# A change to a kernel

A Trainium2 kernel in raw Bass. Each change is traced through the code before it is run; then its result is given, and at the end why.

## The inputs

The reference program's inputs, by name, type and shape:

~~~text
x: float32 [4, 512, 256]
ctx_1024: float32 [4, 64, 256]
L0_attn_lambdas: float32 [6, 1, 1, 256]
L0_attn_k_A: float32 [256, 64]
L0_attn_k_B: float32 [64, 256]
L0_attn_g_A: float32 [256, 128]
L0_attn_g_B: float32 [128, 256]
L0_attn_w_A: float32 [256, 64]
L0_attn_w_B: float32 [64, 256]
L0_attn_w_miu: float32 [1, 1, 256]
L0_attn_a_A: float32 [256, 64]
L0_attn_a_B: float32 [64, 256]
L0_attn_a_time: float32 [1, 1, 256]
L0_attn_x_A: float32 [256, 192]
L0_attn_x_B: float32 [6, 32, 256]
L0_attn_x_miu: float32 [1, 1, 256]
L0_attn_x_time: float32 [4, 64]
L0_attn_gn_gamma: float32 [256]
L0_attn_gn_beta: float32 [256]
L0_attn_rW: float32 [256, 256]
L0_attn_kW: float32 [256, 256]
L0_attn_vW: float32 [256, 256]
L0_attn_oW: float32 [256, 256]
L0_xattn_Wq: float32 [16, 256, 16]
L0_xattn_bq: float32 [16, 16]
L0_xattn_Wk: float32 [16, 256, 16]
L0_xattn_bk: float32 [16, 16]
L0_xattn_Wv: float32 [16, 256, 16]
L0_xattn_bv: float32 [16, 16]
L0_xattn_Wo: float32 [256, 256]
L0_xattn_bo: float32 [256]
L0_ffn_Wg: float32 [256, 8]
L0_ffn_bg: float32 [8]
L0_ffn_W1: float32 [8, 256, 1024]
L0_ffn_W2: float32 [8, 256, 1024]
L0_ffn_W3: float32 [8, 1024, 256]
L1_attn_in_proj_w: float32 [4, 256, 1024]
L1_attn_conv_w: float32 [4, 512, 4]
L1_attn_conv_b: float32 [4, 512]
L1_attn_x_proj_w: float32 [4, 512, 48]
L1_attn_dt_proj_w: float32 [4, 16, 512]
L1_attn_dt_proj_b: float32 [4, 512]
L1_attn_A_log: float32 [4, 512, 16]
L1_attn_D: float32 [4, 512]
L1_attn_out_proj_w: float32 [4, 512, 256]
L1_attn_ln_w: float32 [4, 256]
L1_attn_ln_b: float32 [4, 256]
L1_xattn_fm_w: float32 [16, 16]
L1_xattn_fm_b: float32 [16]
L1_xattn_fc_w: float32 [256, 512]
L1_xattn_fc_b: float32 [256]
L1_ffn_ln1_g: float32 [256]
L1_ffn_ln1_b: float32 [256]
L1_ffn_w1: float32 [1024, 256]
L1_ffn_b1: float32 [1024]
L1_ffn_ln2_g: float32 [1024]
L1_ffn_ln2_b: float32 [1024]
L1_ffn_w2: float32 [256, 1024]
L1_ffn_b2: float32 [256]
~~~

## The kernel

This version passes the check below. Parts that the changes do not touch are left out, as marked.

~~~python
from contextlib import ExitStack
import numpy as np
import concourse.bass as bass
from concourse import mybir
F32 = mybir.dt.float32
BF16 = mybir.dt.bfloat16
U32 = mybir.dt.uint32
I32 = mybir.dt.int32
ALU = mybir.AluOpType
ACT = mybir.ActivationFunctionType
AX = mybir.AxisListType
ds, ts = bass.ds, bass.ts
P = 128
B, T, D = 4, 512, 256
TOK = B * T
NT = TOK // P
TPB = T // P
DC = D // P
LN_EPS = 1e-5
class Steps:
    def __init__(self, sem, names, before=0):
        self.sem, self.names, self.next, self.before = sem, names.split(), 0, before
# ... lines 23 to 27 left out
    def at(self, name, turn=0):
        return self.sem, (turn + self.before) * len(self.names) + self.names.index(name) + 2
    def done(self, turn=0):
# ... lines 31 to 34 left out
    def sb(name, shape, dt=F32):
        return ctx.enter_context(nc.sbuf_tensor(name, shape, dt))
    def pb(name, shape, dt=F32):
        return ctx.enter_context(nc.psum_tensor(name, shape, dt))
    def sem(name):
        return ctx.enter_context(nc.semaphore(name))
# ... lines 41 to 44 left out
def begin(eng, *steps):
    for s in steps:
        eng.sem_inc(s.sem, 1 + s.before * len(s.names))
def full(t):
    return t[tuple(slice(None) for _ in t.shape)]
# ... lines 50 to 52 left out
    sb, pb, sem = memory(nc, ctx)
    m = Shared()
    m.x = sb("x", [P, NT, D])
    m.ident = sb("ident", [P, P])
# ... lines 57 to 72 left out
    sb, pb, sem = memory(nc, ctx)
# ... lines 74 to 82 left out
    at = np.arange(width)
# ... lines 84 to 133 left out
LN_VECTOR, LN_SCALAR = "lnstats lnmean lneps lnrstd lnout", "lnsqrt"
class ln_buffers:
    def __init__(self, sb, name, n):
        self.n = n
        self.stats, self.mv = sb(f"{name}_stats", [P, n, 6]), sb(f"{name}_mv", [P, n, 2])
        self.sd, self.rstd = sb(f"{name}_sd", [P, n]), sb(f"{name}_rstd", [P, n])
def ln_vector(nc, v, m, dve, act, turn, ln, src, dst, eps=LN_EPS, pre="ln"):
    ln_statistics(nc, v, m, dve, turn, ln, src, eps, pre)
    ln_normalise(nc, v, dve, act, turn, ln, src, dst, pre)
def ln_statistics(nc, v, m, dve, turn, ln, src, eps=LN_EPS, pre="ln"):
# ... lines 144 to 153 left out
def ln_normalise(nc, v, dve, act, turn, ln, src, dst, pre="ln"):
# ... lines 155 to 160 left out
def ln_scalar(nc, a, dve, act, turn, ln, pre="ln"):
    a.wait_ge(*dve.at(pre + "eps", turn))
    nc.scalar.activation(ln.sd[:, :], ln.sd[:, :], ACT.Sqrt).then_inc(*act(pre + "sqrt"))
# ... lines 164 to 176 left out
def rwkv_features(nc, g, m):
    with ExitStack() as ctx:
        sb, pb, sem = memory(nc, ctx)
# ... lines 180 to 189 left out
        xs = sb("rf_xs", [P, TPB, D])
        xT = sb("rf_xT", [P, DC, T + 1])
# ... lines 192 to 203 left out
        bank = [pb(f"rf_p{i}", [P, 512]) for i in range(8)]
        weights_in, x_staged = sem("rf_weights_in"), sem("rf_x_staged")
        zeroed = sem("rf_zeroed")
        signal = lambda name, steps: Steps(sem(f"rf_{name}"), steps, 2)
# ... lines 208 to 274 left out
                    nc.vector.scalar_tensor_tensor(wide(yw), wide(yw), 0.0, wide(e1), ALU.max, ALU.add).then_inc(*dve_t("sp"))
# ... lines 276 to 487 left out
def rwkv_scan(nc, g, m):
# ... lines 489 to 492 left out
    with ExitStack() as ctx:
        sb, pb, sem = memory(nc, ctx)
# ... lines 495 to 508 left out
        S = sb("rs_S", [P, NCH + 1, DC, N1])
# ... lines 510 to 515 left out
        bank = [pb(f"rs_p{i}", [P, 512]) for i in range(8)]
# ... lines 517 to 520 left out
        signal = lambda name, steps: Steps(sem(f"rs_{name}"), steps, 1)
        each = lambda name: " ".join(f"{name}{h}" for h in heads) + " "
# ... lines 523 to 527 left out
        dvf, acf = signal("vector_f", "cum dif left right base end"), signal("scalar_f", "ep em")
        pes, dvs, acs = signal("tensor_s", "s0 s1 s2 s3 y"), signal("vector_s", "s0 s1 s2 s3 carry"), signal("scalar_s", "y")
# ... lines 530 to 541 left out
        with nc.Block() as block:
# ... lines 543 to 705 left out
            def _(t):
# ... lines 707 to 735 left out
                def body(it, state=True):
# ... lines 737 to 775 left out
                    for q in range(NCH):
                        s = slice(CH * q, CH * q + CH)
                        for h in heads:
                            hp, po = half[h]
                            hc = slice(h * N1, (h + 1) * N1)
# ... lines 781 to 801 left out
        sb, pb, sem = memory(nc, ctx)
# ... lines 803 to 805 left out
        gn, ln = ln_buffers(sb, "ro_gn", NG), ln_buffers(sb, "ro_ln", TPB)
# ... lines 807 to 809 left out
        bank = [pb(f"ro_p{i}", [P, 512]) for i in range(4)]
        weights_in = sem("ro_weights_in")
        signal = lambda name, steps: Steps(sem(f"ro_{name}"), steps, 1)
# ... lines 813 to 896 left out
HC = H2 // DC
def cross_attention(nc, g, m):
    UN = TPB * DC
    NPAIR = HC // 2
    NE = 4
    LAG = 3
    with ExitStack() as ctx:
        sb, pb, sem = memory(nc, ctx)
# ... lines 905 to 912 left out
        xs = sb("ca_xs", [P, TPB, D])
        xT, qT = sb("ca_xT", [P, DC, T]), sb("ca_qT", [P, DC, T])
# ... lines 915 to 918 left out
        mx, sm = sb("ca_mx", [P, NE, HC]), sb("ca_sm", [P, NE, HC])
        E, A = sb("ca_E", [P, NE, HC, SK]), sb("ca_A", [P, NE, HC, SK])
        aT = sb("ca_aT", [P, DC, NPAIR, T])
        oT = sb("ca_oT", [P, DC, T])
        ln = ln_buffers(sb, "ca_ln", TPB)
        bank = [pb(f"ca_p{i}", [P, 512]) for i in range(8)]
        context_in, weights_in = sem("ca_context_in"), sem("ca_weights_in")
        us = range(UN)
        signal = lambda name, steps: Steps(sem(f"ca_{name}"), steps, 1)
# ... lines 928 to 952 left out
                    nc.gpsimd.tensor_copy(xs[:, :, :], m.x[:, ds(TPB * b, TPB), :]).then_inc(*pool_h("xs"))
# ... lines 954 to 984 left out
                    def at(u):
                        a.wait_ge(*pe_u.at(f"at{u}", b))
                        tl, c = u // DC, u % DC
                        nc.scalar.activation(aT[:, c, :, tl * P:(tl + 1) * P], bank[6 + u % 2][:, :].rearrange("p (j n) -> p j n", j=NPAIR), ACT.Copy).then_inc(*act_u(f"at{u}"))
# ... lines 989 to 1089 left out
                    def at(u):
                        t.wait_ge(*pool_u.at(f"nm{u}", b))
                        if u == 0:
                            t.wait_ge(*dve_t.at("res", b - 1))
                        if u >= 2:
                            t.wait_ge(*act_u.at(f"at{u - 2}", b))
                        for j in range(NPAIR):
                            i = nc.tensor.transpose(bank[6 + u % 2][:, j * P:(j + 1) * P], A[:, u % NE, 2 * j:2 * j + 2, :].rearrange("p h s -> p (h s)"), m.ident[:, :])
                        i.then_inc(*pe_u(f"at{u}"))
# ... lines 1099 to 1137 left out
def expert_memory(nc, ctx, m):
    sb, pb, sem = memory(nc, ctx)
    m.rows_in = nc.dram_tensor("expert_rows", [SLOTS, D], F32, kind="Internal").ap()
    m.rows_out = nc.dram_tensor("expert_results", [SLOTS + 1, D], F32, kind="Internal").ap()
# ... lines 1142 to 1145 left out
    m.w_in = [sem(f"me_w_in{e}") for e in range(NE5)]
# ... lines 1147 to 1149 left out
def moe_route(nc, g, m):
    with ExitStack() as ctx:
        sb, pb, sem = memory(nc, ctx)
# ... lines 1153 to 1155 left out
        first = sb("mr_first", [P, E8, NT])
        expert = sb("mr_expert", [P, NT, E8])
        xs, xT = sb("mr_xs", [P, TPB, D]), sb("mr_xT", [P, DC, T])
# ... lines 1159 to 1163 left out
        before, seq = sb("mr_before", [P, E8, NT]), sb("mr_seq", [P, NT, E8])
        tot = sb("mr_tot", [P, E8, NT])
        pick = sb("mr_pick", [P, 2, NT, E8])
        pos, over, slot = sb("mr_pos", [P, 2, NT]), sb("mr_over", [P, 2, NT]), sb("mr_slot", [P, 2, NT])
        bank = [pb(f"mr_p{i}", [P, 512]) for i in range(4)]
# ... lines 1169 to 1174 left out
        act2 = Steps(sem("mr_scalar2"), "exp")
        dve2 = Steps(sem("mr_vector2"), "top topi topf hot label tot scan before seq pick pos over cap slot1 slot2 slot "
                     "idx diff one w1 w2")
        with nc.Block() as block:
# ... lines 1179 to 1194 left out
                    nc.gpsimd.tensor_copy(xs[:, :, :], m.x[:, ds(TPB * b, TPB), :]).then_inc(*pool("xs"))
# ... lines 1196 to 1225 left out
            def _(v):
# ... lines 1227 to 1229 left out
                tt, tsc = nc.vector.tensor_tensor, nc.vector.tensor_scalar
# ... lines 1231 to 1268 left out
                nc.vector.tensor_reduce(full(pos), full(pick), AX.X, ALU.add).then_inc(*dve2("pos"))
# ... lines 1270 to 1288 left out
def moe_experts(nc, g, m):
    NE, FC = NE5, FC5
    disp, outs, W12, W3, w_in = m.rows_in, m.rows_out, m.W12, m.W3, m.w_in
    TURNS = E8 // NE
    with ExitStack() as ctx:
        sb, pb, sem = memory(nc, ctx)
# ... lines 1295 to 1300 left out
        ln = ln_buffers(sb, "me_ln", TPB)
        bank = [pb(f"me_p{i}", [P, 512]) for i in range(8)]
# ... lines 1303 to 1309 left out
        dve2 = Steps(sem("me_vector2"), "y1 y2 " + LN_VECTOR)
        act2 = Steps(sem("me_scalar2"), LN_SCALAR)
        idx = lambda k, i: bass.IndirectOffsetOnAxis(ap=m.slot[:, k, i:i + 1], axis=0)
        with nc.Block() as block:
# ... lines 1314 to 1340 left out
            def _(a):
# ... lines 1342 to 1344 left out
                with a.Fori(0, TURNS) as i:
                    for e in es:
# ... lines 1347 to 1362 left out
                        nc.scalar.activation(oe[e][0:CT[2][1], 2, :], bank[7][0:CT[2][1], 0:D], ACT.Copy).then_inc(*act(f"o{e}"))
# ... lines 1364 to 1370 left out
            def _(v):
                begin(v, dve, dve2)
                with v.Fori(0, TURNS) as i:
# ... lines 1374 to 1379 left out
                v.wait_ge(*dve.turns(TURNS))
                stt = nc.vector.scalar_tensor_tensor
                for b in range(B):
# ... lines 1383 to 1390 left out
                    ln_vector(nc, v, m, dve2, act2, b, ln, x, x)
            @block.tensor
            def _(t):
                begin(t, pe)
                with t.Fori(0, TURNS) as i:
                    for e in es:
# ... lines 1397 to 1402 left out
                        for c in range(DC):
                            for q, (s0, n) in enumerate(CT):
                                s = nc.tensor.transpose(bank[c][:, s0:s0 + n], xe[e][0:n, q, c * P:(c + 1) * P], m.ident[0:n, 0:n])
                        s.then_inc(*pe(f"xT{e}"))
                        t.wait_ge(w_in[e], 48 * i + 48)
# ... lines 1408 to 1422 left out
        sb, pb, sem = memory(nc, ctx)
# ... lines 1424 to 1429 left out
NL6, DI, DSTATE, DCONV, DTR = 4, 512, 16, 4, 16
MC = DI // P
SPLIT = 8
SU, CU = DSTATE // SPLIT, 2
NBUF, NBC = 4, 3
def mamba(nc, g, m):
    TURNS = NL6 * B
    UN = SPLIT * MC // CU
    us = range(UN)
    assert MC == B
    with ExitStack() as ctx:
        sb, pb, sem = memory(nc, ctx)
        scratch = nc.dram_tensor("mamba_BC", [TURNS, 2 * DSTATE, T], F32, kind="Internal").ap()
        stash = nc.dram_tensor("mamba_x", [P, NT, D], F32, kind="Internal").ap()
        in_w, out_w = sb("mb_in_w", [P, DC, 2 * DI]), sb("mb_out_w", [P, MC, D])
        xp_w, dt_w = sb("mb_xp_w", [P, MC, DTR + 2 * DSTATE]), sb("mb_dt_w", [DTR, DI])
        convd, diagD = sb("mb_convd", [P, MC * DCONV, P]), sb("mb_diagD", [P, MC, P])
        colv = sb("mb_columns", [P, NL6 * MC, 2])
# ... lines 1448 to 1454 stand in the diff
        yg0, yg1 = sb("mb_yg0", [P, 2, CU, T]), sb("mb_yg1", [P, CU, T])
        poly, lnv = sb("mb_poly", [P, MC, T]), sb("mb_lnv", [P, MC, T])
        z = upad[:, :, DCONV - 1:]
        pr = sb("mb_pr", [DTR + 2 * DSTATE, T])
# ... lines 1459 to 1473 stand in the diff
        per = lambda *names: " ".join(f"{n}{k}{c}" for k in us for c in "ab" for n in names)
# ... lines 1475 to 1486 stand in the diff
        def sz(turn, c):
            return sz1[:, turn % 2, c - CU, :] if c >= CU else sz0[:, c, :]
        def yg(turn, c):
            return yg1[:, c - CU, :] if c >= CU else yg0[:, turn % 2, c, :]
        def buffer(k, it):
            return BC[(UN * it + k) % NBC]
        def layer(turn):
            return turn // B
        def tiles(turn, i=0, n=TPB):
            at = TPB * (turn % B) + i
            return m.x[:, at:at + n, :]
        def row(turn, i):
            return m.x[:, TPB * (turn % B) + i, :]
        def colj(j, c, k):
            return colv[:, MC * layer(j) + c, k:k + 1]
        with nc.Block() as block:
            @block.sync
            def _(sp):
                def input_weights(l):
                    sp.dma_start(full(in_w), g["L1_attn_in_proj_w"][l].rearrange("(c p) n -> p c n", p=P)).then_inc(iw_in, 16)
                    sp.dma_start(full(convd), g["mamba_taps"][l]).then_inc(cw_in, 16)
                def skips(l):
                    sp.dma_start(full(diagD), g["mamba_skips"][l]).then_inc(dd_in, 16)
                def feature_weights(l):
                    sp.dma_start(full(xp_w), g["L1_attn_x_proj_w"][l].rearrange("(c p) n -> p c n", p=P)).then_inc(w_in, 16)
                    sp.dma_start(full(dt_w), g["L1_attn_dt_proj_w"][l]).then_inc(w_in, 16)
                def tail_weights(l):
                    sp.dma_start(full(out_w), g["L1_attn_out_proj_w"][l].rearrange("(c p) n -> p c n", p=P)).then_inc(ow_in, 16)
                def affine_weights(l):
                    sp.dma_start(full(lnw), g["L1_attn_ln_w"][l:l + 1, :].rearrange("o n -> (o n)").partition_broadcast(P)).then_inc(lw_in, 16)
                    sp.dma_start(full(lnb), g["L1_attn_ln_b"][l:l + 1, :].rearrange("o n -> (o n)").partition_broadcast(P)).then_inc(lw_in, 16)
                def load_bc(k, it):
                    e = k % HALF
                    src = scratch[it:it + 1, :, :].rearrange("o (x n) t -> (o x) n t", x=2)[:, SU * e:SU * (e + 1), :].partition_broadcast(P)
                    sp.dma_start(full(buffer(k, it)), src).then_inc(bc_in[(UN * it + k) % NBC], 16)
                def store_bc(j):
                    sp.wait_ge(*acf.at("pr", j))
                    sp.dma_start(scratch[j:j + 1, :, :].rearrange("o n t -> (o n) t"), pr[DTR:, :]).then_inc(bc_out, 16)
                for dst, src in ((full(A), g["L1_attn_A_log"].rearrange("l (c p) n -> p (l c) n", p=P)),
                                 (full(colv), g["mamba_columns"])):
                    sp.dma_start(dst, src).then_inc(all_in, 16)
# ... lines 1528 to 1530 left out
                sp.dma_start(stash, full(m.x)).then_inc(stashed, 16)
                store_bc(0)
                sp.wait_ge(bc_out, 16)
                for k in range(NBC):
                    load_bc(k, 0)
                for it in range(TURNS):
                    j, l = it + 1, layer(it)
                    more, ending = j < TURNS, l + 1 < NL6
                    for k in range(NBC, UN):
                        kb, tb = before(k, it, NBC)
                        sp.wait_ge(*pos.at(f"hc{kb}b", tb))
# ... lines 1542 to 1545 left out
                        if k == 8 and it % B == 1:
                            sp.wait_ge(*pot.at("lb", B * l - 1))
# ... lines 1548 to 1550 left out
                        if k == 11 and it % B == 2 and ending:
                            sp.wait_ge(*ppf.at("d3", j))
                            feature_weights(l + 1)
                        if k == 13 and it % B == 2 and ending:
                            sp.wait_ge(*ppf.at("z3", j))
                            input_weights(l + 1)
                        if k == 13 and it % B == 3 and ending:
                            sp.wait_ge(*pps.at("D1", it))
                            skips(l + 1)
                    if more:
                        sp.wait_ge(bc_out, 16 * j + 16)
                        for k in range(NBC):
# ... lines 1563 to 1572 stand in the diff
            @block.gpsimd
# ... lines 1574 to 1580 stand in the diff
                def large_part(j):
# ... lines 1582 to 1588 stand in the diff
                    po.wait_ge(*pof.at("pl", j))
                    tt(delta[:, j % 2, :, :], full(lnv), full(poly), ALU.add).then_inc(*pof("dl"))
                def rate_input(j):
                    po.wait_ge(*pof.at("dl", j))
                    tt(full(poly), delta[:, j % 2, :, :], u[:, j % 2, :, :], ALU.mult).then_inc(*pof("du"))
                def affine(turn):
                    spread = lambda r: r[:, :].rearrange("p (o n) -> p o n", o=1).broadcast_to([P, TPB, D])
                    po.wait_ge(*dvt.at("lnrstd", turn))
                    for i in range(TPB):
                        s = nc.gpsimd.tensor_scalar(row(turn, i), row(turn, i), ln.mv[:, i, 0:1], ln.rstd[:, i:i + 1], ALU.subtract, ALU.mult)
                    s.then_inc(*pot("ln"))
                    po.wait_ge(lw_in, 32 * layer(turn) + 32)
                    po.wait_ge(*pot.at("ln", turn))
# ... lines 1602 to 1611 stand in the diff
                        for c, part in enumerate("ab"):
                            po.wait_ge(*dvs.at(f"sc{k}{part}", it))
                            hk = h[k % NBUF][:, c, :, :]
                            tt(hk, hk, buffer(k, it)[:, 1, :, :], ALU.mult).then_inc(*pos(f"hc{k}{part}"))
                        if it + 1 < TURNS and k == 10:
                            large_part(it + 1)
                        if it + 1 < TURNS and k == 11:
                            small_part(it + 1)
                        if it + 1 < TURNS and k == 12:
                            rate_sum(it + 1)
                        if it + 1 < TURNS and k == 13:
                            rate_input(it + 1)
# ... lines 1624 to 1638 stand in the diff
                        i = av(xT[:, c, :], bank[c][:, :], ACT.Copy)
                    i.then_inc(*acf("xT"))
                def copy_u(j, c):
                    if c == 0:
                        a.wait_ge(*pof.at("pl", j - 1))
                    a.wait_ge(*ppf.at(f"u{c}", j))
                    av(upad[:, c, DCONV - 1:], bank[c % 2][:, :], ACT.Copy).then_inc(*acf(f"u{c}"))
                def silu_u(j, c):
                    if c == 0:
                        a.wait_ge(*pps.at("D1", j - 2))
                        a.wait_ge(*pof.at("du", j - 2))
                    a.wait_ge(*ppf.at(f"v{c}", j))
                    av(u[:, j % 2, c, :], bank[c % 2][:, :], ACT.Silu, bias=colj(j, c, CB)).then_inc(*acf(f"v{c}"))
                def silu_z(j, c):
                    a.wait_ge(*(dvg.at("gate1", j - 2) if c >= CU else dvg.at("gate0", j - 1)))
                    a.wait_ge(*ppf.at(f"z{c}", j))
                    av(sz(j, c), bank[c % 2][:, :], ACT.Silu).then_inc(*acf(f"z{c}"))
                def copy_pr(j):
                    a.wait_ge(*ppf.at("pr", j))
                    a.wait_ge(bc_out, 16 * j)
                    av(pr[:, :], bank[0][0:DTR + 2 * DSTATE, :], ACT.Copy).then_inc(*acf("pr"))
                def softplus1(j, cs):
                    if cs[0] == 0:
                        a.wait_ge(*acs.at(f"dA{UN - 1}b", j - 2))
                        a.wait_ge(*pof.at("du", j - 2))
                    for c in cs:
                        a.wait_ge(*ppf.at(f"d{c}", j))
                        av(z[:, c, :], bank[1 - c % 2][:, :], ACT.Abs, bias=colj(j, c, DTB))
                        av(delta[:, j % 2, c, :], bank[1 - c % 2][:, :], ACT.Relu, bias=colj(j, c, DTB)).then_inc(*acf(f"d{c}"))
                def softplus2(j):
                    a.wait_ge(*acf.at("d3", j))
                    av(z, z, ACT.Exp, scale=-1.0).then_inc(*acf("ze"))
                    a.wait_ge(*acf.at("ze", j))
                    a.wait_ge(*pof.at("dl", j - 1))
                    av(full(lnv), z, ACT.Ln, bias=1.0).then_inc(*acf("ln"))
                    a.wait_ge(*acf.at("ln", j))
                    av(full(lnv), full(lnv), ACT.Relu, bias=shift[:, 0:1]).then_inc(*acf("mx"))
# ... lines 1676 to 1684 stand in the diff
                    for c, part in enumerate("ab"):
                        a.wait_ge(*dvs.at(f"bx{kb}{part}", tb))
                        av(du[c][:, :], poly[:, half * CU + c, :], ACT.Copy).then_inc(*acd(f"du{half}{part}"))
# ... lines 1688 to 1710 stand in the diff
                    for k in us:
                        e, half = k % HALF, k // HALF
                        if k == 0:
                            a.wait_ge(*pof.at("dl", it))
                        kb, tb = before(k, it, 2)
                        for c, part in enumerate("ab"):
                            a.wait_ge(*dvs.at(f"sc{kb}{part}", tb))
                            for s in range(SU):
                                mc, n = half * CU + c, e * SU + s
                                i = av(dA[k % 2][:, c, s, 1:], delta[:, it % 2, mc, 1:], ACT.Exp, scale=A[:, MC * layer(it) + mc, n:n + 1])
                            i.then_inc(*acs(f"dA{k}{part}"))
# ... lines 1722 to 1732 left out
                            copy_pr(j)
                        if more and k == 8:
                            softplus1(j, (0, 1))
                        if more and k == 9:
                            softplus1(j, (2, 3))
                            softplus2(j)
                        if more and k in (11, 12):
                            silu_z(j, 2 * k - 22)
# ... lines 1741 to 1752 stand in the diff
                flat = lambda t: t.rearrange("p s t -> p (s t)")
                begin(v, dvf, dvs, dvg, dvt, dve2)
                v.wait_ge(prepared, 2)
                nc.vector.memset(shift[:, 0:1], -float(np.log1p(SMALL)))
                nc.vector.memset(shift[:, 1:2], -(3.0 ** 0.5) / 4.0)
                nc.vector.memset(shift[:, 2:3], LN_EPS)
                nc.vector.memset(shift[:, 3:4], 13.0 / 16.0)
                tsc(full(A), full(A), -1.0, None, ALU.mult).then_inc(prepared, 1)
                v.wait_ge(prepared, 3)
                def clip(j):
                    v.wait_ge(*acf.at("ln", j))
                    tsc(z, z, SMALL, None, ALU.min).then_inc(*dvf("zs"))
                def gate(it, half):
                    v.wait_ge(*pps.at(f"y{HALF * half + HALF - 1}", it))
                    v.wait_ge(*ppt.at("out", it - 2))
                    v.wait_ge(*acf.at("z3", it))
                    for c in range(CU):
                        i = tt(yg(it, half * CU + c), ybank[c][:, :], sz(it, half * CU + c), ALU.mult)
                    i.then_inc(*dvg(f"gate{half}"))
                def residual(turn):
                    v.wait_ge(*ppt.at("out", turn))
                    v.wait_ge(stashed, 16)
                    for half in range(2):
                        xv = tiles(turn, 2 * half, 2)
                        i = tt(xv, bank[half][:, :].rearrange("p (t n) -> p t n", t=2), xv, ALU.add)
                    i.then_inc(*dvt("res"))
                    v.wait_ge(*dvt.at("res", turn))
                    v.wait_ge(*pot.at("ln", turn - 1))
                    for i in range(TPB):
                        s = nc.vector.bn_stats(ln.stats[:, i, :], row(turn, i))
                    s.then_inc(*dvt("lnstats"))
                    v.wait_ge(*dvt.at("lnstats", turn))
                    for i in range(TPB):
                        s = nc.vector.bn_aggr(ln.mv[:, i, :], ln.stats[:, i, :])
                    s.then_inc(*dvt("lnmean"))
# ... lines 1788 to 1794 stand in the diff
                    for k in us:
                        half = k // HALF
                        kb, tb = before(k, it, NBUF)
                        v.wait_ge(*pps.at(f"y{kb}", tb))
                        wait_bc(v, k, it)
                        for c, part in enumerate("ab"):
                            kp, tp = (k, it) if c else before(k, it, 1)
                            if k % HALF == 0:
                                v.wait_ge(*acd.at(f"du{half}{part}", it))
                            v.wait_ge(*dvs.at(f"sc{kp}{'ab'[1 - c]}", tp))
                            tt(full(bx), du[c][:, :].rearrange("p (o t) -> p o t", o=1).broadcast_to([P, SU, T]),
                               buffer(k, it)[:, 0, :, :], ALU.mult).then_inc(*dvs(f"bx{k}{part}"))
                            v.wait_ge(*dvs.at(f"bx{k}{part}", it))
                            v.wait_ge(*acs.at(f"dA{k}{part}", it))
                            nc.vector.tensor_tensor_scan(flat(h[k % NBUF][:, c, :, :]), flat(dA[k % 2][:, c, :, :]), flat(full(bx)), 0.0,
                                                         ALU.mult, ALU.add).then_inc(*dvs(f"sc{k}{part}"))
                        if it and k == 0:
                            gate(it - 1, 1)
                        if k == HALF:
                            gate(it, 0)
                        if more and k == 9:
                            clip(j)
                        if it and k == 13:
# ... lines 1818 to 1848 stand in the diff
                def u_part(j, c):
                    if c == 0:
                        t.wait_ge(iw_in, 16 * layer(j) + 16)
                    t.wait_ge(*acf.at(f"u{c - 2}" if c >= 2 else "xT", j))
                    inner(bank[c % 2], c * P).then_inc(*ppf(f"u{c}"))
                def conv_part(j, c):
                    if c == 0:
                        t.wait_ge(cw_in, 16 * layer(j) + 16)
                    t.wait_ge(*acf.at(f"v{c - 2}" if c >= 2 else "u3", j))
                    product(nc, bank[c % 2][:, :], [(convd[:, c * DCONV + k, :], upad[:, c, k:k + T]) for k in range(DCONV)]).then_inc(*ppf(f"v{c}"))
                def z_part(j, c):
                    t.wait_ge(*acf.at(f"z{c - 2}" if c >= 2 else "d3", j))
                    inner(bank[c % 2], DI + c * P).then_inc(*ppf(f"z{c}"))
                def projection(j):
                    t.wait_ge(*acf.at("v3", j))
                    t.wait_ge(w_in, 32 * layer(j) + 32)
                    product(nc, bank[0][0:DTR + 2 * DSTATE, :], [(xp_w[:, c, :], u[:, j % 2, c, :]) for c in range(MC)]).then_inc(*ppf("pr"))
                def rate(j, cs):
                    for c in cs:
                        t.wait_ge(*acf.at(f"d{c - 2}" if c >= 2 else "pr", j))
                        mm(bank[1 - c % 2][:, :], dt_w[:, c * P:(c + 1) * P], pr[0:DTR, :], start=True, stop=True).then_inc(*ppf(f"d{c}"))
                def out(turn, free):
                    t.wait_ge(*dvg.at("gate1", turn))
                    t.wait_ge(*free)
                    t.wait_ge(ow_in, 16 * layer(turn) + 16)
                    for q in range(TPB):
                        i = product(nc, bank[q // 2][:, (q % 2) * D:(q % 2 + 1) * D],
                                    [(yg(turn, c)[:, q * P:(q + 1) * P], out_w[:, c, :]) for c in range(MC)])
                    i.then_inc(*ppt("out"))
# ... lines 1878 to 1883 stand in the diff
                rate(0, range(MC))
                for c in range(MC):
                    z_part(0, c)
                x_part(1)
                for it in range(TURNS):
                    j = it + 1
                    more = j < TURNS
                    for k in us:
                        e, half = k % HALF, k // HALF
                        if e == 0:
                            t.wait_ge(*(dvg.at("gate0", it) if half else dvg.at("gate1", it - 1)))
                            t.wait_ge(dd_in, 16 * layer(it) + 16)
                            for c in range(CU):
                                i = mm(ybank[c][:, :], diagD[:, half * CU + c, :], u[:, it % 2, half * CU + c, :], start=True, stop=False)
                            i.then_inc(*pps(f"D{half}"))
                        for c, part in enumerate("ab"):
                            t.wait_ge(*pos.at(f"hc{k}{part}", it))
                            for s in range(SU):
                                i = mm(ybank[c][:, :], m.ident[:, :], h[k % NBUF][:, c, s, :], start=False, stop=e == HALF - 1 and s == SU - 1)
                        i.then_inc(*pps(f"y{k}"))
# ... lines 1904 to 1911 left out
                        if more and k == 5:
                            rate(j, (0, 1))
                        if more and k == 6:
                            rate(j, (2, 3))
# ... lines 1916 to 1918 left out
                        if it and k == 10:
                            out(it - 1, acf.at("z3", j if more else it))
                        if j + 1 < TURNS and k == 13:
                            x_part(j + 1)
                t.wait_ge(*dvt.at("res", TURNS - 2))
                out(TURNS - 1, acf.at("z3", TURNS - 1))
def feature_attention(nc, g, m):
    UN = TPB * DC
    NPAIR = HC // 2
    NE = 4
    LAG = 3
    FO = 2 * D // P
    with ExitStack() as ctx:
        sb, pb, sem = memory(nc, ctx)
# ... lines 1933 to 1939 left out
        xs, xT = sb("fa_xs", [P, TPB, D]), sb("fa_xT", [P, DC, T])
# ... lines 1941 to 1945 left out
        mx, sm = sb("fa_mx", [P, NE, HC]), sb("fa_sm", [P, NE, HC])
        E, A = sb("fa_E", [P, NE, HC, SK]), sb("fa_A", [P, NE, HC, SK])
        aT = sb("fa_aT", [P, DC, NPAIR, T])
        oT = sb("fa_oT", [P, FO, T])
        ln = ln_buffers(sb, "fa_ln", TPB)
        bank = [pb(f"fa_p{i}", [P, 512]) for i in range(8)]
        context_in, weights_in, negated, mapped = sem("fa_context_in"), sem("fa_weights_in"), sem("fa_negated"), sem("fa_mapped")
        us = range(UN)
        signal = lambda name, steps: Steps(sem(f"fa_{name}"), steps, 1)
        lagging = lambda now, late: " ".join(f"{now}{u}" + (f" {late}{u - LAG}" if u >= LAG else "") for u in us) + "".join(f" {late}{u}" for u in us[-LAG:])
        pe_h, pe_u, pe_t = signal("tensor_h", "xT z"), signal("tensor_u", lagging("sc", "at")), signal("tensor_t", "o fc")
        dve_h, dve_t = signal("vector_h", "vz kbd vbd"), signal("vector_t", "res fcb " + LN_VECTOR)
# ... lines 1958 to 1960 left out
        with nc.Block() as block:
# ... lines 1962 to 1972 left out
            def _(po):
                begin(po, pool_h, pool_u)
                po.wait_ge(context_in, 32)
                def stage(b):
                    hold(po, m, pe_h.at("xT", b - 1))
                    nc.gpsimd.tensor_copy(cx[:, :], ctx2[:, ds(b, 1), :].rearrange("p o n -> p (o n)"))
                    nc.gpsimd.tensor_copy(xs[:, :, :], m.x[:, ds(TPB * b, TPB), :]).then_inc(*pool_h("xs"))
                def body(b, following=True):
                    for u in us:
# ... lines 1982 to 1984 left out
                        nc.gpsimd.tensor_tensor(A[:, u % NE, :, :], E[:, u % NE, :, :],
                                                sm[:, u % NE, :].rearrange("p (h o) -> p h o", o=1).broadcast_to([P, HC, SK]), ALU.mult).then_inc(*pool_u(f"nm{u}"))
# ... lines 1987 to 2015 left out
                    def at(u):
                        a.wait_ge(*pe_u.at(f"at{u}", b))
                        tl, c = u // DC, u % DC
                        nc.scalar.activation(aT[:, c, :, tl * P:(tl + 1) * P], bank[6 + u % 2][:, :].rearrange("p (j n) -> p j n", j=NPAIR), ACT.Copy).then_inc(*act_u(f"at{u}"))
# ... lines 2020 to 2128 left out
                    def at(u):
                        t.wait_ge(*pool_u.at(f"nm{u}", b))
                        if u == 0:
                            t.wait_ge(*dve_t.at("res", b - 1))
                        if u >= 2:
                            t.wait_ge(*act_u.at(f"at{u - 2}", b))
                        for j in range(NPAIR):
                            i = nc.tensor.transpose(bank[6 + u % 2][:, j * P:(j + 1) * P], flat(A[:, u % NE, 2 * j:2 * j + 2, :]), m.ident[:, :])
                        i.then_inc(*pe_u(f"at{u}"))
# ... lines 2138 to 2172 left out
def quantised_ffn(nc, g, m):
    HF = 1024
    FC = HF // P
    with ExitStack() as ctx:
        sb, pb, sem = memory(nc, ctx)
# ... lines 2178 to 2191 left out
        stats, mv, sd, rstd = (sb(f"qf_{n}", s) for n, s in (("stats", [P, TPB, 2, 6]), ("mv", [P, TPB, 2]), ("sd", [P, TPB]), ("rstd", [P, TPB])))
        bank = [pb(f"qf_p{i}", [P, 512]) for i in range(4)]
# ... lines 2194 to 2199 left out
        each = lambda name: " ".join(f"{name}{q}" for q in tl)
        signal = lambda name, steps: Steps(sem(f"qf_{name}"), steps, 2)
# ... lines 2202 to 2204 left out
        act1, act2 = signal("scalar_1", "ansqrt q h1T " + each("g")), signal("scalar_2", "bnsqrt " + each("q") + " " + each("h2T") + " cnsqrt")
        dve1 = signal("vector_1", pre("an", LN_VECTOR) + " g1 b1n " + quant("a") + " " + each("e"))
        dve_st = signal("vector_stats", "bnstats bnmean bneps")
        dve2 = signal("vector_2", "bnrstd " + each("bnout") + " " + each("g2_") + " " + quant("b") + " res b2 " + pre("cn", LN_VECTOR))
        pool2 = signal("pool_2", each("b2n"))
        row = lambda n, w: rows[n][:, :].rearrange("p (o n) -> p o n", o=1).broadcast_to([P, TPB, w])
        with nc.Block() as block:
# ... lines 2212 to 2278 left out
            def _(v):
                begin(v, dve1, dve2, dve_st, ws)
                tt, stt, tsc = nc.vector.tensor_tensor, nc.vector.scalar_tensor_tensor, nc.vector.tensor_scalar
# ... lines 2282 to 2355 left out
                nc.vector.tensor_copy(identb[:, :], m.ident[:, :]).then_inc(*ws("ident"))
# ... lines 2357 to 2474 left out
~~~

## The check

Each version is built for the chip and then run in the instruction-level simulator with its race detector on. The run must end, and the outputs must be finite and agree with the reference within bounds. A version can fail by a data race, a semaphore race, a deadlock, NaN or inf, wrong values, a read of memory that it has not written, or a refusal by the build. The simulator fills memory that was never written with NaN and refuses most reads of bytes that still belong to an earlier tile.

## Change 1, to the kernel above

~~~diff
--- before.py
+++ after.py
@@ -1448,7 +1448,7 @@
         A = sb("mb_A", [P, NL6 * MC, DSTATE])
         shift = sb("mb_shift", [P, 4])
         lnw, lnb = sb("mb_lnw", [P, D]), sb("mb_lnb", [P, D])
-        xs, xT = sb("mb_xs", [P, TPB, D]), sb("mb_xT", [P, DC, T])
+        xT = sb("mb_xT", [P, DC, T])
         upad = sb("mb_upad", [P, MC, T + DCONV - 1])
         u, delta = sb("mb_u", [P, 2, MC, T]), sb("mb_delta", [P, 2, MC, T])
         sz0, sz1 = sb("mb_sz0", [P, CU, T]), sb("mb_sz1", [P, 2, CU, T])
@@ -1459,15 +1459,16 @@
         BC = [sb(f"mb_BC{i}", [P, 2, SU, T]) for i in range(NBC)]
         dA = [sb(f"mb_dA{i}", [P, CU, SU, T]) for i in range(2)]
         h = [sb(f"mb_h{i}", [P, CU, SU, T]) for i in range(NBUF)]
-        ln, fln = ln_buffers(sb, "mb_ln", TPB), ln_buffers(sb, "mb_fln", NT)
+        ln = ln_buffers(sb, "mb_ln", TPB)
+        fln = [ln_buffers(sb, f"mb_fln{i}", 2 * TPB) for i in range(2)]
         ybank = [pb(f"mb_y{i}", [P, 512]) for i in range(CU)]
         du = [pb(f"mb_du{i}", [P, 512]) for i in range(CU)]
         bx = pb("mb_bx", [P, SU, T])
         bank = [pb(f"mb_p{i}", [P, 512]) for i in range(2)]
         CB, DTB = 0, 1
         HALF = UN // 2
-        all_in, iw_in, cw_in, w_in, ow_in, dd_in, stashed, lw_in, back, bc_out, prepared, staged = (
-            sem(f"mb_{n}") for n in ("all_in", "iw_in", "cw_in", "w_in", "ow_in", "dd_in", "stashed", "lw_in", "back", "bc_out", "prepared", "staged"))
+        all_in, iw_in, cw_in, w_in, ow_in, dd_in, stashed, lw_in, back, bc_out, prepared, padded = (
+            sem(f"mb_{n}") for n in ("all_in", "iw_in", "cw_in", "w_in", "ow_in", "dd_in", "stashed", "lw_in", "back", "bc_out", "prepared", "padded"))
         bc_in = [sem(f"mb_bc_in{i}") for i in range(NBC)]
         cs, ms = range(CU), range(MC)
         each = lambda *names: " ".join(f"{n}{c}" for c in ms for n in names)
@@ -1475,12 +1476,12 @@
         signal = lambda name, steps, before=2: Steps(sem(f"mb_{name}"), steps, before)
         ppf, ppt = signal("tensor_f", f"xT {each('u')} {each('v')} pr {each('d')} {each('z')}"), signal("tensor_t", "out")
         pps = signal("tensor_s", "D0 " + " ".join(f"y{k}" for k in us[:HALF]) + " D1 " + " ".join(f"y{k}" for k in us[HALF:]))
-        acf = signal("scalar_f", f"xT {each('u')} {each('v')} pr {each('d')} ze ln mx {each('z')} sh sq xs")
+        acf = signal("scalar_f", f"xT {each('u')} {each('v')} pr {each('d')} ze ln mx {each('z')}")
         acs, act_ = signal("scalar_s", per("dA")), signal("scalar_t", "lnsqrt")
         dvf, dvs = signal("vector_f", "zs"), signal("vector_s", per("bx", "sc"))
-        acd, dvg = signal("scalar_d", "du0a du0b du1a du1b"), signal("vector_g", "gate0 gate1")
+        acq, acd, dvg = signal("scalar_q", "sh sq"), signal("scalar_d", "du0a du0b du1a du1b"), signal("vector_g", "gate0 gate1")
         dvt = signal("vector_t", "res lnstats lnmean lnrstd")
-        pof, pos, pot = signal("pool_f", "ll pl dl du"), signal("pool_s", per("hc")), signal("pool_t", "ln lw lb", B)
+        pof, pos, pot = signal("rate", "ll pl dl du"), signal("pool_s", per("hc")), signal("affine", "ln lw lb", B)
         dve2, act2 = Steps(sem("mb_vector2"), "res " + LN_VECTOR), Steps(sem("mb_scalar2"), LN_SCALAR)
         def before(k, it, n):
             return (k - n, it) if k >= n else (k - n + UN, it - 1)
@@ -1563,10 +1564,10 @@
                             kb, tb = before(k, j, NBC)
                             sp.wait_ge(*pos.at(f"hc{kb}b", tb))
                             load_bc(k, j)
-                sp.wait_ge(*acs.at(f"dA{UN - 1}b", TURNS - 1))
+                sp.wait_ge(*pps.at("D1", TURNS - 1))
                 sp.wait_ge(*pof.at("du", TURNS - 1))
                 sp.wait_ge(stashed, 16)
-                sp.dma_start(delta[:, :, :, :].rearrange("p a c t -> p (a c t)"), stash.rearrange("p t d -> p (t d)")).then_inc(back, 16)
+                sp.dma_start(u[:, :, :, :].rearrange("p a c t -> p (a c t)"), stash.rearrange("p t d -> p (t d)")).then_inc(back, 16)
             def wait_bc(eng, k, it):
                 n = UN * it + k
                 eng.wait_ge(bc_in[n % NBC], 16 * (n // NBC) + 16)
@@ -1574,7 +1575,7 @@
             def _(po):
                 tt = nc.gpsimd.tensor_tensor
                 begin(po, pof, pos, pot)
-                nc.gpsimd.memset(upad[:, :, 0:DCONV - 1], 0.0)
+                nc.gpsimd.memset(upad[:, :, 0:DCONV - 1], 0.0).then_inc(padded, 1)
                 for i in range(2):
                     s = nc.gpsimd.memset(dA[i][:, :, :, 0:1], 0.0)
                 s.then_inc(prepared, 1)
@@ -1582,7 +1583,7 @@
                     po.wait_ge(*acf.at("mx", j))
                     tt(full(lnv), full(lnv), delta[:, j % 2, :, :], ALU.add).then_inc(*pof("ll"))
                 def small_part(j):
-                    po.wait_ge(*acf.at("sq", j))
+                    po.wait_ge(*acq.at("sq", j))
                     tt(full(poly), full(poly), z, ALU.mult).then_inc(*pof("pl"))
                 def rate_sum(j):
                     po.wait_ge(*pof.at("ll", j))
@@ -1602,10 +1603,6 @@
                     tt(tiles(turn), tiles(turn), spread(lnw), ALU.mult).then_inc(*pot("lw"))
                     po.wait_ge(*pot.at("lw", turn))
                     tt(tiles(turn), tiles(turn), spread(lnb), ALU.add).then_inc(*pot("lb"))
-                large_part(0)
-                small_part(0)
-                rate_sum(0)
-                rate_input(0)
                 for it in range(TURNS):
                     for k in us:
                         wait_bc(po, k, it)
@@ -1624,15 +1621,10 @@
                         if it > 1 and k == 3:
                             affine(it - 2)
                 affine(TURNS - 2)
-                affine(TURNS - 1)
             @block.scalar
             def _(a):
                 av = nc.scalar.activation
-                begin(a, acf, acs, acd, act_, act2)
-                def stage_x(j):
-                    a.wait_ge(*pot.at("lb", j - B))
-                    a.wait_ge(*ppf.at("xT", j - 1))
-                    av(full(xs), tiles(j), ACT.Copy).then_inc(*acf("xs"))
+                begin(a, acf, acs, acq, acd, act_, act2)
                 def copy_x(j):
                     a.wait_ge(*ppf.at("xT", j))
                     for c in range(DC):
@@ -1676,9 +1668,9 @@
                 def softplus3(j):
                     a.wait_ge(*dvf.at("zs", j))
                     a.wait_ge(*acd.at("du1b", j - 1))
-                    av(full(poly), z, ACT.Square, scale=3.0 ** -0.5, bias=shift[:, 1:2]).then_inc(*acf("sh"))
-                    a.wait_ge(*acf.at("sh", j))
-                    av(full(poly), full(poly), ACT.Identity, bias=shift[:, 3:4]).then_inc(*acf("sq"))
+                    av(full(poly), z, ACT.Square, scale=3.0 ** -0.5, bias=shift[:, 1:2]).then_inc(*acq("sh"))
+                    a.wait_ge(*acq.at("sh", j))
+                    av(full(poly), full(poly), ACT.Identity, bias=shift[:, 3:4]).then_inc(*acq("sq"))
                 def inputs(it, half):
                     kb, tb = before(half * HALF, it, 1)
                     a.wait_ge(*pof.at("du", it))
@@ -1688,23 +1680,20 @@
                 def root(turn):
                     a.wait_ge(*dvt.at("lnmean", turn))
                     av(ln.sd[:, :], ln.mv[:, :, 1], ACT.Sqrt, bias=shift[:, 2:3]).then_inc(*act_("lnsqrt"))
-                a.wait_ge(all_in, 32)
-                av(full(A), full(A), ACT.Exp).then_inc(prepared, 1)
-                a.wait_ge(prepared, 3)
-                a.wait_ge(*ppf.at("xT", -1))
-                av(full(xs), tiles(0), ACT.Copy).then_inc(staged, 1)
                 copy_x(0)
                 for c in ms:
                     copy_u(0, c)
+                a.wait_ge(all_in, 32)
+                av(full(A), full(A), ACT.Exp).then_inc(prepared, 1)
                 for c in ms:
                     silu_u(0, c)
                 copy_pr(0)
+                a.wait_ge(prepared, 3)
                 softplus1(0, ms)
                 softplus2(0)
+                softplus3(0)
                 for c in ms:
                     silu_z(0, c)
-                softplus3(0)
-                stage_x(1)
                 for it in range(TURNS):
                     j = it + 1
                     more = j < TURNS
@@ -1741,12 +1730,11 @@
                             silu_z(j, 2 * k - 21)
                         if more and k == 12:
                             softplus3(j)
-                            if j + 1 < TURNS:
-                                stage_x(j + 1)
                         if it and k == 15:
                             root(it - 1)
+                ln_scalar(nc, a, dve2, act2, 0, fln[0])
                 root(TURNS - 1)
-                ln_scalar(nc, a, dve2, act2, 0, fln)
+                ln_scalar(nc, a, dve2, act2, 1, fln[1])
             @block.vector
             def _(v):
                 tt, stt, tsc = nc.vector.tensor_tensor, nc.vector.scalar_tensor_tensor, nc.vector.tensor_scalar
@@ -1788,7 +1776,41 @@
                 def inverse(turn):
                     v.wait_ge(*act_.at("lnsqrt", turn))
                     nc.vector.reciprocal(ln.rstd[:, :], ln.sd[:, :]).then_inc(*dvt("lnrstd"))
+                def first_rate():
+                    v.wait_ge(*acf.at("mx", 0))
+                    tt(full(lnv), full(lnv), delta[:, 0, :, :], ALU.add).then_inc(*pof("ll"))
+                    v.wait_ge(*acq.at("sq", 0))
+                    tt(full(poly), full(poly), z, ALU.mult).then_inc(*pof("pl"))
+                    v.wait_ge(*pof.at("ll", 0))
+                    v.wait_ge(*pof.at("pl", 0))
+                    tt(delta[:, 0, :, :], full(lnv), full(poly), ALU.add).then_inc(*pof("dl"))
+                    v.wait_ge(*pof.at("dl", 0))
+                    tt(full(poly), delta[:, 0, :, :], u[:, 0, :, :], ALU.mult).then_inc(*pof("du"))
+                def last_affine():
+                    turn = TURNS - 1
+                    spread = lambda r: r[:, :].rearrange("p (o n) -> p o n", o=1).broadcast_to([P, TPB, D])
+                    v.wait_ge(*pot.at("lb", turn - 1))
+                    v.wait_ge(*dvt.at("lnrstd", turn))
+                    for i in range(TPB):
+                        s = tsc(row(turn, i), row(turn, i), ln.mv[:, i, 0:1], ln.rstd[:, i:i + 1], ALU.subtract, ALU.mult)
+                    s.then_inc(*pot("ln"))
+                    v.wait_ge(lw_in, 32 * layer(turn) + 32)
+                    v.wait_ge(*pot.at("ln", turn))
+                    tt(tiles(turn), tiles(turn), spread(lnw), ALU.mult).then_inc(*pot("lw"))
+                    v.wait_ge(*pot.at("lw", turn))
+                    tt(tiles(turn), tiles(turn), spread(lnb), ALU.add).then_inc(*pot("lb"))
+                def add_input(i):
+                    first = 2 * TPB * i
+                    v.wait_ge(*pot.at("lb", TURNS - 4 + 2 * i + 1))
+                    v.wait_ge(back, 16)
+                    tt(m.x[:, first:first + 2 * TPB, :].rearrange("p t d -> p (t d)"), m.x[:, first:first + 2 * TPB, :].rearrange("p t d -> p (t d)"),
+                       u[:, i, :, :].rearrange("p c t -> p (c t)"), ALU.add).then_inc(*dve2("res"))
+                def last_norm(i):
+                    v.wait_ge(*dve2.at("res", i))
+                    x = lambda n: m.x[:, 2 * TPB * i + n, :]
+                    ln_vector(nc, v, m, dve2, act2, i, fln[i], x, x)
                 clip(0)
+                first_rate()
                 for it in range(TURNS):
                     j = it + 1
                     more = j < TURNS
@@ -1818,31 +1840,29 @@
                             residual(it - 1)
                         if it and k == 15:
                             inverse(it - 1)
+                add_input(0)
                 gate(TURNS - 1, 1)
+                last_norm(0)
                 residual(TURNS - 1)
                 inverse(TURNS - 1)
-                v.wait_ge(*pot.at("lb", TURNS - 1))
-                v.wait_ge(back, 16)
-                tt(m.x[:, :, :].rearrange("p t d -> p (t d)"), m.x[:, :, :].rearrange("p t d -> p (t d)"),
-                   delta[:, :, :, :].rearrange("p a c t -> p (a c t)"), ALU.add).then_inc(*dve2("res"))
-                x = lambda i: m.x[:, i, :]
-                ln_vector(nc, v, m, dve2, act2, 0, fln, x, x)
+                last_affine()
+                add_input(1)
+                last_norm(1)
             @block.tensor
             def _(t):
                 mm = nc.tensor.matmul
                 begin(t, ppf, pps, ppt)
                 def x_part(j):
                     if j == 0:
-                        t.wait_ge(staged, 1)
                         t.wait_ge(m.consts_in, m.n_consts)
                     else:
-                        t.wait_ge(*acf.at("xs", j - 1))
+                        t.wait_ge(*pot.at("lb", j - B))
                         t.wait_ge(*acf.at("z3", j - 1))
                     if j > 2:
                         t.wait_ge(*dvt.at("res", j - 3))
                     for c in range(DC):
                         for q in range(TPB):
-                            i = nc.tensor.transpose(bank[c][:, q * P:(q + 1) * P], xs[:, q, c * P:(c + 1) * P], m.ident[:, :])
+                            i = nc.tensor.transpose(bank[c][:, q * P:(q + 1) * P], m.x[:, TPB * (j % B) + q, c * P:(c + 1) * P], m.ident[:, :])
                     i.then_inc(*ppf("xT"))
                 def inner(bk, f0):
                     return product(nc, bk[:, :], [(in_w[:, k, f0:f0 + P], xT[:, k, :]) for k in range(DC)])
@@ -1878,6 +1898,7 @@
                 x_part(0)
                 for c in range(MC):
                     u_part(0, c)
+                t.wait_ge(padded, 1)
                 for c in range(MC):
                     conv_part(0, c)
                 projection(0)
~~~

### Trace

1. Hunks in order.
   - `xs` (SBUF) is removed. `fln` becomes two `ln_buffers` of 8 tiles.
   - Semaphore `staged` is removed and `padded` is added.
   - `acf` loses `sh sq xs`. A new `acq` has `sh sq`. `pof` and `pot` get new semaphore names.
   - The final stash reload goes to `u` instead of `delta`, with a wait on `D1`.
   - The gpsimd `upad` memset increments `padded`.
   - Gpsimd drops the turn-0 rate work and `affine(TURNS - 1)`.
   - Scalar drops both stagings, reorders its prologue and runs `ln_scalar` twice.
   - Vector gains `first_rate`, `last_affine`, `add_input` and `last_norm`.
   - Tensor transposes straight from `m.x` and waits on `padded`.

2. Space and operands. `xs` frees 4*256*4 = 4096 bytes per partition. Two `fln` sets of 8 hold what one set of 16 held. The new transpose input `m.x[:, TPB * (j % B) + q, c * P:(c + 1) * P]` is a [128,128] fp32 SBUF operand. The new vector operands are all SBUF fp32 starting at partition 0, so no two inputs start in different quadrants. All are legal.

3. Semaphore arithmetic of `pof`: 4 names, before = 2. `begin` on gpsimd adds 1+8 = 9. Turn 0 `ll` is 8+0+2 = 10, `pl` 11, `dl` 12, `du` 13. These four increments now come from vector. Could they precede the gpsimd `begin`? Vector first passes `v.wait_ge(prepared, 2)`. Before vector's own increment, 2 needs both scalar's and gpsimd's, and gpsimd's follows its `begin`. Thus 9 is always there first.

4. Could gpsimd's turn-1 `ll` (14) mix with vector's turn 0? `large_part(1)` waits for `acf` `mx` of turn 1. That comes after `softplus2(1)`, which waits for `pof.at("dl", 0)` = 12. As for `du` = 13, `inputs` waits for `pof.at("du", it)`, and the first vector `bx` needs `du0a` from it. The scalar work at k = 9 is behind scans that need that `bx`. Turn 0 is complete before 14 is produced.

5. `first_rate` data. `mx` of turn 0 orders scalar's `lnv` and `delta`; `sq` orders `poly`. The `dl` write over `delta[:, 0]` follows a wait on `ll`, its last reader. The `du` write over `poly` follows a wait on `dl`. `u[:, 0]` was written at the `v` steps, earlier in `acf` than `mx`. Is any same-engine dependency left without a wait? Each one in this function has its own.

6. Prologue cycle check. Scalar runs `copy_x`, `copy_u`, waits `all_in` 32, Exp of `A`, `silu_u`, `copy_pr`, waits `prepared` 3, `softplus1`, `softplus2`, `softplus3`, then `silu_z`. `prepared` 3 needs gpsimd's memsets, scalar's Exp and vector's negation, none of which waits on a later scalar step. `softplus3(0)` waits `zs`, which `clip(0)` gives after `ln`. `z_part(0)` waits `d3`, already signalled. `copy_u(0, 0)` waits `pof` at (−1+2)*4+1+2 = 7, met by `begin`'s 9. Every wait has a producer ahead of it.

7. Early reads on scalar. `silu_u` uses `colv` as bias and stands after `all_in`. `shift` is first read in `softplus2`, after `prepared` 3. `A` is not exponentiated before its load. All are written in time.

8. `upad` columns 0..2. Scalar used to be behind `prepared` before `copy_u`; that ordering is gone. `copy_u` writes columns 3 onward, disjoint from the memset. `conv_part` reads `k:k + T` with k = 0, so it includes column 0; `t.wait_ge(padded, 1)` stands in front of the first one. Closed.

9. Step order of `acf`. With `sh sq xs` gone, a turn is xT, u, v, pr, d, ze, ln, mx, z. In the loop `softplus1`/`softplus2` run at k = 8 and 9, `silu_z` at 11 and 12, and `softplus3` after them at 12. In the prologue `softplus3` comes before `silu_z`. Because `sh` and `sq` have their own semaphore, both orders count correctly. Gpsimd's `small_part` waits `acq`, and scalar `begin`s `acq`.

10. `x_part` reads `m.x` on tensor. Turn 0: the tiles come from an earlier phase, and `consts_in` covers the identity. Turn 1: `pot.at("lb", -3)` = 1*3+2+2 = 7, met by 13. Turn 4 (called at it = 2, k = 13): waits `lb` of turn 0, which `affine(0)` gives at it = 2, k = 3. Turn 15 waits `lb` of turn 11, given at it = 13, k = 3. Does a writer overtake the read? `residual(j)` waits `ppt` `out` of turn j, issued later on tensor; the Trainium skill's TensorE page states that matmuls start and complete in program order. The same tiles' previous writer ended at `lb`.

11. PSUM reuse in `x_part`. It keeps `z3` of j−1 and `res` of j−3; for j = it+2 the latter is turn it−1, whose `out` used the banks at k = 10. `xT` is overwritten only after the new transposes, which follow the last `z_part` in tensor order. Nothing was lost with the `xs` wait except the order on `xs` itself.

12. Reload into `u`. Size: 2*4*512 = 4096 elements, equal to 16*256. Readers of `u`: projection (before `D1` on tensor), `D0`/`D1`, the rate input (`du` wait) and turn 0's `first_rate`. `D1` of turn 15 is the last matmul over `u`, and the sync queue waits for it and for `du` of 15. The full completion count on `back` guards the reader, as the skill's DMA page requires.

13. `add_input(0)` waits `pot` `lb` at turn 16−4+0+1 = 13, which covers tiles 0..7, and reads `u[:, 0]`, the first 2048 elements: tiles 0..7. `add_input(1)` waits `lb` of 15 and takes tiles 8..15 with `u[:, 1]`. Does waiting for `back` before `gate(TURNS - 1, 1)` block anything? The reload needs `D1` (which needs `gate0`, done at k = 8), `du`, and the last BC loads up to `hc12`. None needs `gate1` of turn 15. `affine(13)` runs at it = 15, k = 3. No cycle.

14. Tail order. Vector: norm 0, `residual(15)`, `inverse(15)`, `last_affine`, `add_input(1)`, norm 1. Scalar: `ln_scalar` 0, `root(15)`, `ln_scalar` 1. They match. `dve2` counts res and five norm steps twice, in order. Tensor's `out(15)` needs `res` of 14 and `gate1` of 15, both before norm 0.

15. `last_affine` increments `pot` after `lb` of 14, so gpsimd has finished its increments. `lnrstd` of 15 and `lw_in` 128 are waited. `residual(15)` waits `ln` of 14 before reusing `ln.stats`, `mv` and, later, `rstd`. Each of the three passes over the rows waits for the last one.

16. The bodies of `Steps.__call__` and `ln_statistics` and sync lines 1528-1530 are left out. The calls keep whole cycles of names, and printed `moe_experts` uses `ln_vector` with turns above 0. No printed line still names `staged` or `xs` of this phase. The riskiest new access is the reload over `u`, closed by the waits on `D1` and `du`; next is the shared `pof`, closed by `prepared` and `dl`. No fault was found, so the forecast is a pass.

Verdict before the run: it passes the check (chance of passing: 88 in 100).

### Result

The version passed the check. It also gave the right result on a Trainium2 chip.

## Why change 1 passed

A near version failed with a data race:

~~~text
RaceCondition: Single-core race (core 0)
READ(mb_upad) without proper synchronization with prior op WRITE(mb_upad) which is Pool instruction #285, but this READ is only synchronized with Pool instructions through #284.
Prior Instruction I-6080 :  PL Memset out=[dt.float32@mb_upad_set:[[2060, 128], [515, 4], [1, 3]]] mode=Const constant=0 
Current Instruction I-14151 :  PE Matmult wait:S[mb_scalar_f]>=48 out=[dt.float32@mb_p0_set:[[512, 128], [1, 512]]] in=[dt.float32@mb_upad_set:[[2060, 128], [1, 512]], dt.float32@mb_convd_set:[[2048, 128], [1, 128]]] start_tensor_calc=True stop_tensor_calc=False tile_size=(128, 128) tile_position=(0, 0) 
~~~

From that version to this one:

~~~diff
--- before.py
+++ after.py
@@ -1468,6 +1468,6 @@
         CB, DTB = 0, 1
         HALF = UN // 2
-        all_in, iw_in, cw_in, w_in, ow_in, dd_in, stashed, lw_in, back, bc_out, prepared = (
-            sem(f"mb_{n}") for n in ("all_in", "iw_in", "cw_in", "w_in", "ow_in", "dd_in", "stashed", "lw_in", "back", "bc_out", "prepared"))
+        all_in, iw_in, cw_in, w_in, ow_in, dd_in, stashed, lw_in, back, bc_out, prepared, padded = (
+            sem(f"mb_{n}") for n in ("all_in", "iw_in", "cw_in", "w_in", "ow_in", "dd_in", "stashed", "lw_in", "back", "bc_out", "prepared", "padded"))
         bc_in = [sem(f"mb_bc_in{i}") for i in range(NBC)]
         cs, ms = range(CU), range(MC)
@@ -1576,5 +1576,5 @@
                 tt = nc.gpsimd.tensor_tensor
                 begin(po, pof, pos, pot)
-                nc.gpsimd.memset(upad[:, :, 0:DCONV - 1], 0.0)
+                nc.gpsimd.memset(upad[:, :, 0:DCONV - 1], 0.0).then_inc(padded, 1)
                 for i in range(2):
                     s = nc.gpsimd.memset(dA[i][:, :, :, 0:1], 0.0)
@@ -1790,4 +1790,5 @@
                     turn = TURNS - 1
                     spread = lambda r: r[:, :].rearrange("p (o n) -> p o n", o=1).broadcast_to([P, TPB, D])
+                    v.wait_ge(*pot.at("lb", turn - 1))
                     v.wait_ge(*dvt.at("lnrstd", turn))
                     for i in range(TPB):
@@ -1898,4 +1899,5 @@
                 for c in range(MC):
                     u_part(0, c)
+                t.wait_ge(padded, 1)
                 for c in range(MC):
                     conv_part(0, c)
~~~

The weak place is `upad` columns 0 to 2. Gpsimd zeroes them, and the tensor engine reads them in `conv_part`, whose first operand `upad[:, c, k:k + T]` starts at column 0.

Before the change, scalar passed `a.wait_ge(prepared, 3)` ahead of staging `xs`, and `x_part(0)` waited for `staged`. The memset was therefore ordered before all turn-0 tensor work, because gpsimd's `prepared` increment follows it. The change drops `staged` and lets `copy_x`, `copy_u` and `silu_u` run before that wait.

The near version had neither `.then_inc(padded, 1)` nor `t.wait_ge(padded, 1)`. It also lacked `v.wait_ge(*pot.at("lb", turn - 1))` in `last_affine`, which does not touch `upad` and is not what the message reports. Its message names the pair: the Pool Memset over three columns of `mb_upad`, and a PE Matmult waiting for `S[mb_scalar_f]>=48`. By the code, `acf` has 21 names, so `u3` of turn 0 is 2*21+4+2 = 48, the wait of `conv_part(0, 0)`. That value orders scalar's copies but not the memset. The message puts the read behind Pool only through #284, while the memset is #285. The message does not say which instruction #284 is.

The rule comes from the message, the code and the skill's PSUM page: a read on another engine of bytes that a compute instruction wrote needs a chain of waits from that instruction, or from a later compute instruction or a drain on the same engine, as `prepared` was. `padded` rises on the memset itself, and tensor waits for it before its first `conv_part`.

The trace in hindsight. The forecast was right. Step 8 decided it: it saw that scalar's `prepared` ordering no longer preceded `copy_u`, and closed the column-0 read with `t.wait_ge(padded, 1)`, the pair that the near version's message names. Recounted: `pof` 9 to 13, `pot` 7 and 13, 4096 elements in `u`, `lb` of turn 13 for tiles 0 to 7, `lw_in` 128.

Step 16 rests on left-out code, the bodies of `Steps.__call__` and `ln_statistics`; steps 3, 9 and 14 use the same counting. The pass settles those doubts for the simulator, and the right result on a Trainium2 chip is separate evidence. Step 16 ranked the reload over `u` as riskiest; the near run points to the `upad` read instead, though step 8 had closed it.

To carry over. When a change removes a staging step or moves a start-up wait later, list every one-time memset that the old wait covered, and check that each first reader on another engine still has a wait that follows from that memset.
